# A change to a kernel

A Trainium2 kernel in raw Bass. Each change is traced through the code before it is run; then its result is given, and at the end why.

## The inputs

From the reference program:

~~~python
kernel_name = 'mk_flamingo_gated_d2_seqx_r8_606c4e'
~~~

The reference program's inputs, by name, type and shape:

~~~text
x: float32 [128, 64, 128]
ctx_1024: float32 [128, 64, 128]
mask_1x1xSxS2_ff0: float32 [1, 1, 64, 64]
mask_BxS2_bk1: bool [128, 64]
g_xattn: float32 [2]
g_ffn: float32 [2]
L0_xattn_Wq: float32 [128, 128]
L0_xattn_bq: float32 [128]
L0_xattn_Wk: float32 [128, 128]
L0_xattn_bk: float32 [128]
L0_xattn_Wv: float32 [128, 128]
L0_xattn_bv: float32 [128]
L0_xattn_Wo: float32 [128, 128]
L0_xattn_bo: float32 [128]
L0_ffn_router_w: float32 [8, 128]
L0_ffn_w_fc: float32 [8, 128, 512]
L0_ffn_b_fc: float32 [8, 512]
L0_ffn_w_proj: float32 [8, 512, 128]
L0_ffn_b_proj: float32 [8, 128]
L1_xattn_Wq: float32 [128, 128]
L1_xattn_bq: float32 [128]
L1_xattn_Wk: float32 [128, 128]
L1_xattn_bk: float32 [128]
L1_xattn_Wv: float32 [128, 128]
L1_xattn_bv: float32 [128]
L1_ffn_W1: float32 [512, 128]
L1_ffn_b1: float32 [512]
L1_ffn_W2: float32 [128, 512]
L1_ffn_b2: float32 [128]
~~~

## The kernel

This version passes the check below. Parts that the changes do not touch are left out, as marked.

~~~python
from contextlib import ExitStack
import concourse.bass as bass
from concourse import mybir
ALU = mybir.AluOpType
ACT = mybir.ActivationFunctionType
AX_X = mybir.AxisListType.X
F32 = mybir.dt.float32
F32R = mybir.dt.float32r
BF16 = mybir.dt.bfloat16
U8 = mybir.dt.uint8
U32 = mybir.dt.uint32
P = 128
BATCH, SEQ, DM = 128, 64, 128
NTOK = BATCH * SEQ
TILES = NTOK // P
QUAD = 4
SUPERS = TILES // QUAD
ST = QUAD * P
HEADS, DH = 16, 8
GROUPS = HEADS // 2
# ... lines 21 to 26 left out
EXPERTS = 8
REGION = NTOK + RT
ETILES = (2 * NTOK + EXPERTS * (RT - 1)) // RT
RW = DM + 4
SPARE = ETILES - 2 * NTOK // RT
PADDED = EXPERTS + SPARE
MAGIC = 12582912.0
HID = 512
CHUNKS = HID // P
CT = 2 * QUAD
NCH = TILES // CT
RING = 4
# ... lines 39 to 45 stand in the diff
    tokens_to, weights_to, ball, tables, ends = (g[n] for n in ("tokens_to", "weights_to", "ball", "tables", "ends"))
    wq, wk, wv, wo, bv, bo = (sb(f"a_{n}", [P, DM], F32) for n in ("wq", "wk", "wv", "wo", "bv", "bo"))
    bq, bk = (sb(f"a_{n}", [P, 1], F32) for n in ("bq", "bk"))
    mask = sb("a_mask", [P, SEQ], F32)
    ctx_in = sb("a_ctx_in", [P, CTX_RING, QUAD, DM], F32)
    diff1, var1, nmr = (sb(f"a_{n}", [P, TILES], F32) for n in ("diff1", "var1", "nmr"))
    xn = sb("a_xn", [P, 2, QUAD, DM], F32)
    xn_t = sb("a_xn_t", [P, ST], F32)
    ctx_t = sb("a_ctx_t", [P, ST], F32)
# ... lines 55 to 59 left out
    probs = sb("a_probs", [P, 4, HEADS, SEQ], F32)
    top = sb("a_top", [P, 4, HEADS], F32)
    probs_t = sb("a_probs_t", [P, 2, GROUPS, P], F32)
    rsum = sb("a_rsum", [P, HEADS], F32)
    heads = sb("a_heads", [P, HEADS, DH], F32)
    heads_t = sb("a_heads_t", [P, P], F32)
    gated = sb("a_gated", [P, QUAD, DM], F32)
    TE = [P, CT, EXPERTS]
    rw = sb("r_rw", [EXPERTS, DM], F32)
    rw_t = sb("r_rw_t", [P, EXPERTS], F32)
    bias_rows = sb("r_bias_rows", [EXPERTS * (CHUNKS + 1), P], F32)
# ... lines 71 to 73 left out
    mv = sb("r_mv", [P, TILES, 2], F32)
# ... lines 75 to 77 left out
    logits, work, order, earlier = (sb(f"r_{n}", TE, F32) for n in ("logits", "work", "order", "earlier"))
    hot = sb("r_hot", [P, 2, CT, EXPERTS], F32)
# ... lines 80 to 83 left out
    before, ones = (sb(f"r_{n}", [P, P], BF16) for n in ("before", "ones"))
    total, upto, resets = (sb(f"r_{n}", [P, EXPERTS, CT + 1], F32) for n in ("total", "upto", "resets"))
    base, count, ntile, tile_end, skip = (sb(f"r_{n}", [P, EXPERTS], F32)
# ... lines 87 to 90 left out
    wk1, wv1, bv1 = (sb(f"n_{n}", [P, DM], F32) for n in ("wk1", "wv1", "bv1"))
# ... lines 92 to 94 left out
    ps_s = ctx.enter_context(nc.psum_tensor("a_ps_s", [P, BANDS, 2, QUAD, SEQ], F32))
    ps_pt = [ctx.enter_context(nc.psum_tensor(f"a_ps_pt{j}", [P, 4, P], F32)) for j in range(2)]
    ps_1 = ctx.enter_context(nc.psum_tensor("a_ps_1", [P, QUAD, P], F32))
    ps_o = ctx.enter_context(nc.psum_tensor("a_ps_o", [P, 512], F32))
    x_in = [sem(f"x_in{n}") for n in range(len(X_LOADS))]
    raw_in = [sem(f"r_raw_in{u}") for u in range(2)]
    sent = [sem(f"r_sent{r}") for r in range(RING)]
    loaded = [sem(f"a_loaded{b}") for b in range(CTX_RING)]
    keys_out, values_out = ([sem(f"n_{n}_out{u}") for u in range(2)] for n in ("keys", "values"))
# ... lines 104 to 114 stand in the diff
     ids, ends_ready, table_step, tables_ready, padded) = (sem("r_" + n) for n in (
         "rw_in", "bias_in", "consts", "const_step", "resets_set", "mv_ready", "var2_ready", "rstd2_ready", "nmr2_ready", "row_ready",
         "x2t_ps", "x2t_sb", "l_ps", "l_sb", "small_ps", "small_sb", "hi_done", "lo_done", "weights_out", "first_pick",
         "second_pick", "ratio_ready", "cn_ps", "placed", "gate_set", "ids", "ends_ready", "table_step", "tables_ready",
         "padded"))
    (kv_in, k1_ps, k1_sb, v1_ps, v1_raw, v1_sb) = (sem("n_" + n) for n in (
        "kv_in", "k1_ps", "k1_sb", "v1_ps", "v1_raw", "v1_sb"))
    FIRST_OPS, SECOND_OPS, PLACE_OPS, GATE_OPS = 5, 8, 7, 4
    CONSTS = 10
# ... lines 124 to 132 stand in the diff
        return bank[:].rearrange("p a b -> p (a b)")
    def exps_of(t):
        return 2 * min(t + 1, TILES)
    def rows_sent(c):
        return 16 * 2 * CT * (c // RING + 1)
    def padding(eng, n, first):
        for columns, src in ((slice(0, DM), zeros[:].unsqueeze(1).broadcast_to([P, RT // P, DM])),
# ... lines 140 to 147 left out
    def _(sp):
        def load_x(n):
            first, end = X_LOADS[n]
            sp.dma_start(x_sb[:, first:end, :], x_view[:, first:end, :]).then_inc(x_in[n], 16)
        def load_ctx(n):
            if n >= CTX_RING:
                sp.wait_ge(ct_ps, n - CTX_RING + 1)
# ... lines 155 to 159 left out
        def store_values(v):
            sp.wait_ge(v1_sb, v + 1)
            sp.dma_start(g["values"][:, QUAD * v:QUAD * v + QUAD, :], values1[:, v % 2]).then_inc(values_out[v % 2], 16)
# ... lines 163 to 170 left out
        for n, name in enumerate(("g_xattn", "g_ffn")):
            sp.dma_start(tg[:, 2 * n:2 * n + 2], d[name].partition_broadcast(P)).then_inc(gates_in, 16)
        for dst, name in ((wv, "Wv"), (wo, "Wo")):
# ... lines 174 to 187 left out
        sp.dma_start(bias_rows[EXPERTS * CHUNKS:, :], d["L0_ffn_b_proj"]).then_inc(bias_in, 16)
# ... lines 189 to 226 left out
        sp.wait_ge(weights_out, 16 * EXPERTS)
# ... lines 228 to 231 left out
    def _(pool):
        pool.memset(ident[:], 0.0).then_inc(ident_step, 1)
# ... lines 234 to 239 left out
        for u in range(2):
            for r in range(2):
                column = vals[u][SEQ * r:SEQ * r + SEQ].rearrange("p t b (g w) -> p (t b g) w", w=2 * VW)
# ... lines 243 to 247 left out
        pool.tensor_scalar(bo[:], bo[:], tg[:, 0:1], None, ALU.mult).then_inc(bo_set, 1)
        pool.wait_ge(bo_set, 1)
        def routing_consts(nth):
# ... lines 251 to 263 left out
            if nth == 2:
                pool.iota(order[:], pattern=[[0, CT], [-1, EXPERTS]], base=EXPERTS, channel_multiplier=0,
# ... lines 266 to 268 left out
                pool.iota(base[:], pattern=[[REGION, EXPERTS]], base=0, channel_multiplier=0,
                          allow_small_or_imprecise_dtypes=True).then_inc(consts, 1)
                pool.iota(total[:, :, 0], pattern=[[REGION, EXPERTS]], base=0, channel_multiplier=0,
# ... lines 272 to 275 left out
                    pool.iota(every[:, :, k, DM], pattern=[[2 * P, RING * CT]], base=k, channel_multiplier=2,
                              allow_small_or_imprecise_dtypes=True).then_inc(ids, 1)
                    pool.memset(every[:, :, k, DM + 2:RW], 0.0).then_inc(ids, 1)
        for s in STEPS:
# ... lines 280 to 285 stand in the diff
                    if m == 0:
                        pool.wait_ge(consts, 2)
                    pool.tensor_tensor(rstd2[:, four], mv[:, four, 1], power[:, 0], ALU.add).then_inc(var2_ready, 1)
                    pool.wait_ge(var2_ready, m + 1)
                    pool.tensor_tensor(rstd2[:, four], rstd2[:, four], power[:, 1], ALU.pow).then_inc(rstd2_ready, 1)
                if there(t - 4, TILES) and j % 2:
                    pool.wait_ge(y_sb, t - 3)
                    if j == 1:
# ... lines 294 to 303 stand in the diff
                if j == 0 and s % 2 == 0 and RING <= c < NCH:
                    pool.wait_ge(sent[c % RING], rows_sent(c - RING))
                    pool.tensor_scalar(rows[:, c % RING, :, :, DM], rows[:, c % RING, :, :, DM],
                                       2.0 * P * CT * RING, 1.0, ALU.add, ALU.mult).then_inc(ids, 1)
# ... lines 308 to 321 left out
    @block.scalar
    def _(act):
        def spread_keys(n, heads_of):
# ... lines 325 to 335 stand in the diff
        def copy_context(n):
            act.wait_ge(ct_ps, n + 1)
            act.activation(ctx_t[:], flat(ps_1), ACT.Copy).then_inc(ct_sb, 1)
        def copy_x(n):
            act.wait_ge(xt_ps, n + 1)
            act.activation(xn_t[:], flat(ps_pt[0]), ACT.Copy).then_inc(xt_sb, 1)
        def queries(n):
            if n >= 2:
                act.wait_ge(s_ps, n * 2 - 2)
            act.wait_ge(q_ps, n + 1)
            act.activation(q_t[:, n % 2], flat(ps_pt[0]), ACT.Identity, bias=bq[:, 0:1], scale=DH ** -0.5)\
                .then_inc(q_sb, 1)
        def std(tiles, nth):
            act.wait_ge(var_ready, nth + 1)
# ... lines 350 to 356 stand in the diff
        act.wait_ge(k_ps, 1)
        spread_keys(0, (0, 1))
        copy_x(0)
# ... lines 360 to 376 stand in the diff
            act.activation(keys1[:, v % 2], band(1), ACT.Identity, bias=bk1[:, 0:1]).then_inc(k1_sb, 1)
# ... lines 378 to 387 stand in the diff
            for h in range(2):
                act.wait_ge(pt_ps, t * 2 - 3 + h)
# ... lines 390 to 396 stand in the diff
            if m // 2 >= RING:
                act.wait_ge(sent[r], rows_sent(m // 2 - RING))
            for k in ks:
                t2 = QUAD * m + k
                act.activation(rows[:, r, QUAD * (m % 2) + k, :, 0:DM],
                               x_sb[:, t2].unsqueeze(1).broadcast_to([P, 2, DM]), ACT.Identity,
                               bias=nmr2[:, t2:t2 + 1], scale=rstd2[:, t2:t2 + 1]).then_inc(row_ready, 1)
        def copy_small():
            act.wait_ge(small_ps, 2)
            act.activation(rw_t[:], ps_pt[0][:, 0, 0:EXPERTS], ACT.Copy).then_inc(small_sb, 1)
            act.activation(ball[:, :, 0:CHUNKS], ps_pt[0][:, 1, 0:EXPERTS * CHUNKS]
                           .rearrange("p (e a) -> p e a", e=EXPERTS), ACT.Copy).then_inc(small_sb, 1)
            act.activation(ball[:, :, CHUNKS], ps_pt[0][:, 1, EXPERTS * CHUNKS:EXPERTS * (CHUNKS + 1)], ACT.Copy)\
                .then_inc(small_sb, 1)
        def copy_x2(m):
# ... lines 412 to 414 left out
            act.activation(x2_t[:], ps_pt[0][:], ACT.Copy).then_inc(x2t_sb, 1)
        def high_parts(e):
# ... lines 417 to 420 left out
            act.activation(hi, raw[:, e % 2], ACT.Copy).then_inc(hi_done, 1)
# ... lines 422 to 424 left out
                act.wait_ge(gate_set, GATE_OPS * c)
            act.activation(ratio[:], diff[:], ACT.Exp).then_inc(ratio_ready, 1)
        for s in STEPS:
# ... lines 428 to 470 stand in the diff
        for e in range(1, EXPERTS, 2):
            padding_of(act, e)
    @block.tensor
    def _(pe):
        def scores(j, u):
            for t in range(2):
                for i in range(BANDS):
                    for b in range(2):
                        at = slice(P * (j + t) + SEQ * b, P * (j + t) + SEQ * b + SEQ)
                        quarter = slice(32 * i, 32 * i + 32)
                        mm = pe.matmul(ps_s[SEQ * b:SEQ * b + SEQ, i, t], q_t[quarter, u, at], spread[quarter, u, :, at],
                                       start=True, stop=True)
            return mm
        def transpose_context(n):
# ... lines 485 to 487 left out
            for k in range(QUAD):
                mm = pe.transpose(ps_1[:, k], ctx_in[:, n % CTX_RING, k, :], ident[:])
            mm.then_inc(ct_ps, 1)
        def transpose_x(n):
            pe.wait_ge(xn_ready, QUAD * n + QUAD)
            for k in range(QUAD):
                mm = pe.transpose(ps_pt[0][:, k], xn[:, n % 2, k, :], ident[:])
            mm.then_inc(xt_ps, 1)
        def keys(n):
            pe.wait_ge(ct_sb, n + 1)
            pe.matmul(flat(ps_1), wk[:], ctx_t[:], start=True, stop=True).then_inc(k_ps, 1)
        def queries(n):
            pe.wait_ge(xt_sb, n + 1)
            pe.matmul(flat(ps_pt[0]), wq[:], xn_t[:], start=True, stop=True).then_inc(q_ps, 1)
        def values(n):
            pe.wait_ge(k_sb, n * 4 + 4)
# ... lines 504 to 524 stand in the diff
        pe.wait_ge(k_in, 32)
        keys(0)
        transpose_x(0)
        pe.wait_ge(q_in, 32)
        queries(0)
        pe.wait_ge(w_in, 16 * 6)
        values(0)
        def small_transposes(t):
            pe.wait_ge(rw_in, 16)
            pe.wait_ge(bias_in, 32)
            rows_of_bias = EXPERTS * (CHUNKS + 1)
            pe.transpose(ps_pt[0][:, 0, 0:EXPERTS], rw[:], ident[0:EXPERTS, 0:EXPERTS]).then_inc(small_ps, 1)
            pe.transpose(ps_pt[0][:, 1, 0:rows_of_bias], bias_rows[:],
                         ident[0:rows_of_bias, 0:rows_of_bias]).then_inc(small_ps, 1)
        def transpose_x2(m):
# ... lines 540 to 542 left out
            for k in range(QUAD):
                mm = pe.transpose(ps_pt[0][:, k], rows[:, m // 2 % RING, QUAD * (m % 2) + k, 0, 0:DM], ident[:])
            mm.then_inc(x2t_ps, 1)
        def router(m):
# ... lines 547 to 549 left out
            for k in range(QUAD):
                at = LOGITS_AT + 32 * (m % 2) + EXPERTS * k
                mm = pe.matmul(ps_o[:, at:at + EXPERTS], x2_t[:, k], rw_t[:], start=True, stop=True)
            mm.then_inc(l_ps, 1)
        def counts(c):
            pe.wait_ge(second_pick, SECOND_OPS * c + SECOND_OPS)
            for at, sums in ((0, before), (1, ones)):
                mm = pe.matmul(ps_o[:, COUNTS_AT + 64 * at:COUNTS_AT + 64 * at + 64], sums[:],
                               chosen[:].rearrange("p t e -> p (t e)"), start=True, stop=True)
            mm.then_inc(cn_ps, 1)
        for s in STEPS:
            n, u, m = s + 1, s % 2, s - 2
            for j in range(QUAD):
                t = s * QUAD + j
                if there(t, TILES) and j % 2 == 0:
                    if j == 0:
                        pe.wait_ge(q_sb, s + 1)
                        pe.wait_ge(k_sb, s * 4 + 4)
# ... lines 568 to 578 stand in the diff
                        pe.wait_ge(placed, PLACE_OPS * min((s - 7) // 2, NCH - 1) + 2)
                    if s % 2 and there(c, NCH):
                        pe.wait_ge(l_sb, min(s - 3, SUPERS))
                        counts(c)
                    if there(s - 3, SUPERS):
                        router(s - 3)
                if there(t - 3, TILES):
                    pe.wait_ge(v_sb, (t - 3) // QUAD * 4 + 4)
                    pe.wait_ge(pt_sb, t * 2 - 4)
                    for gr in range(GROUPS):
                        for b in range(2):
                            cols = slice(2 * VW * gr, 2 * VW * gr + 2 * VW)
# ... lines 591 to 612 stand in the diff
                                              .rearrange("p j k -> p (j k)"), ident[:])
# ... lines 614 to 648 stand in the diff
        def row_stats(n):
            first, end = X_LOADS[n]
            dve.wait_ge(x_in[n], 16)
            for t in range(first, end):
                dve.bn_stats(stats[:, t], x_sb[:, t]).then_inc(stats1, 1)
        def variances(tiles, nth):
            mu, df, var = mean[:, tiles], diff1[:, tiles], var1[:, tiles]
            two = stats[:, tiles]
            dve.wait_ge(stats1, tiles.stop)
            dve.tensor_tensor(mu, two[:, :, 1], two[:, :, 4], ALU.add).then_inc(step1, 1)
            dve.tensor_tensor(df, two[:, :, 1], two[:, :, 4], ALU.subtract).then_inc(step1, 1)
# ... lines 660 to 675 left out
        def wide(x):
            return x.unsqueeze(2).broadcast_to(TE)
# ... lines 678 to 691 left out
        def second_choice(c):
# ... lines 693 to 702 left out
            dve.tensor_tensor(diff[:], best[:, 1], best[:, 0], ALU.subtract).then_inc(second_pick, 1)
# ... lines 704 to 734 left out
        def gates(c):
# ... lines 736 to 746 left out
            dve.tensor_scalar(rows[:, r, :, 0, DM + 1], inv[:], tg[:, 2:3], None, ALU.mult).then_inc(gate_set, 1)
# ... lines 748 to 761 left out
        def values(s):
            if s == 0:
                dve.wait_ge(ones_set, 4)
                dve.wait_ge(w_in, 16 * 6)
            dve.wait_ge(v_ps, s + 1)
            if s >= 2:
                dve.wait_ge(o_ps, (s - 1) * QUAD)
            for b in range(2):
                for r in range(2):
                    src = ps_1[SEQ * b:SEQ * b + SEQ].rearrange("p t (g r e) -> p t g r e", r=2, e=DH)
                    bias = bv[SEQ * b:SEQ * b + SEQ].rearrange("p (g r e) -> p g r e", r=2, e=DH)
                    out = vals[s % 2][SEQ * r:SEQ * r + SEQ, :, b].rearrange("p t (g w) -> p t g w", w=2 * VW)
                    dve.tensor_tensor(out[:, :, :, VW * r:VW * r + DH], src[:, :, :, r],
                                      bias[:, :, r].unsqueeze(1).broadcast_to([SEQ, QUAD, GROUPS, DH]),
                                      ALU.add).then_inc(v_sb, 1)
        def take_logits(m):
# ... lines 778 to 780 left out
            dve.tensor_copy(logits[:, QUAD * (m % 2):QUAD * (m % 2) + QUAD].rearrange("p t e -> p (t e)"),
                            ps_o[:, LOGITS_AT + 32 * (m % 2):LOGITS_AT + 32 * (m % 2) + 32]).then_inc(l_sb, 1)
        def row_offsets(m):
            four = slice(QUAD * m, QUAD * m + QUAD)
            dve.wait_ge(rstd2_ready, m + 1)
            dve.scalar_tensor_tensor(out=nmr2[:, four], in0=mv[:, four, 0], scalar=-1.0, in1=rstd2[:, four],
                                     op0=ALU.mult, op1=ALU.mult).then_inc(nmr2_ready, 1)
        def add_bias(n):
# ... lines 789 to 791 left out
            xs = x_sb[:, QUAD * n:QUAD * n + QUAD, :]
            dve.tensor_tensor(xs, xs, bo[:].unsqueeze(1).broadcast_to([P, QUAD, DM]), ALU.add).then_inc(bo_added, 1)
        def low_parts(e):
            dve.wait_ge(hi_done, e + 1)
            own_parts = parts[:, e % 2].rearrange("p (k w) n -> p k w n", w=2)
            dve.tensor_tensor(own_parts[:, :, 1], raw[:, e % 2], own_parts[:, :, 0].bitcast(F32), ALU.subtract)\
                .then_inc(lo_done, 1)
        for s in STEPS:
            for j in range(QUAD):
# ... lines 801 to 815 stand in the diff
                        dve.wait_ge(pt_ps, t * 2 - 6)
                    dve.tensor_tensor(probs[:, j].rearrange("p (i k) q -> p i k q", i=BANDS), ps_s[:, :, j % 2],
                                      mask[:].unsqueeze(1).unsqueeze(1).broadcast_to([P, BANDS, QUAD, SEQ]),
                                      ALU.subtract).then_inc(s_sb, 1)
                if there(t - 3, TILES):
                    dve.wait_ge(o_ps, t - 2)
                    if t - 3 >= 1:
                        dve.wait_ge(ot_ps, t - 3)
                    o = ps_o[:, 0:VB].rearrange("p (h w) -> p h w", w=VW)
                    dve.reciprocal(rsum[:], o[:, :, DH]).then_inc(rsum_ready, 1)
                c = (s - 5) // 2
                if j == 1 and there(s - 3, SUPERS):
                    take_logits(s - 3)
                if j == 1 and s % 2 and there(c, NCH):
                    take_counts(c)
                if there(t - 3, TILES):
# ... lines 832 to 839 stand in the diff
                    if j == 2:
                        gates(c)
                c = (s - 4) // 2
                if s % 2 == 0 and there(c, NCH):
                    if j == 1:
# ... lines 845 to 850 stand in the diff
                    add_bias(s + 1)
                if j == 3 and s % 2 and there(s // 2, EXPERTS):
                    low_parts(s // 2)
                if there(t, TILES):
                    dve.wait_ge(s_sb, t + 1)
                    dve.tensor_reduce(top[:, j], probs[:, j], AX_X, ALU.max).then_inc(top_ready, 1)
# ... lines 857 to 865 left out
                if v is not None:
                    if v == 0:
                        dve.wait_ge(kv_in, 64)
                    dve.wait_ge(v1_ps, v + 1)
                    if v >= 2:
                        dve.wait_ge(values_out[v % 2], 16 * (v // 2))
                    dve.tensor_tensor(values1[:, v % 2],
                                      band(2 + v % 2).rearrange("p (k c) -> p k c", c=DM),
                                      bv1[:].unsqueeze(1).broadcast_to([P, QUAD, DM]), ALU.add).then_inc(v1_raw, 1)
# ... lines 875 to 882 left out
        then(dve.tensor_tensor(count[:], total[:, :, 0], base[:], ALU.subtract))
        then(dve.tensor_scalar(ntile[:], count[:], 1.0 / RT, (RT - 1.0) / RT - 0.5 + 0.5 / RT, ALU.mult, ALU.add))
        then(dve.tensor_scalar(ntile[:], ntile[:], MAGIC, MAGIC, ALU.add, ALU.subtract))
# ... lines 886 to 890 left out
        for e in range(EXPERTS):
# ... lines 892 to 906 left out
def there(n, count):
    return not isinstance(n, int) or 0 <= n < count
# ... lines 909 to 915 left out
def layer1_attention(nc, ctx, d, g, sb, sem):
    x_sb, ident, tg = g["x_sb"], g["ident"], g["tanh_gates"]
# ... lines 918 to 931 left out
    mv = sb("c_mv", [P, TILES, 2], F32)
    std = sb("c_std", [P, TILES], F32)
    xn = sb("c_xn", [P, 2, QUAD, DM], F32)
    xn_t = sb("c_xn_t", [P, ST], F32)
    q = sb("c_q", [P, ST], F32)
    ntop = sb("c_ntop", [P, 2, QUAD], F32)
    probs = sb("c_probs", [P, 2, QUAD, P], F32)
# ... lines 939 to 941 left out
    def bank(name):
        return ctx.enter_context(nc.psum_tensor(name, [P, QUAD, P], F32))
    ps_x, ps_q, ps_pt, ps_w = (bank(f"c_ps_{n}") for n in ("x", "q", "pt", "w"))
    ps_s, ps_o = ([bank(f"c_ps_{n}{u}") for u in range(2)] for n in "so")
    two_in = [sem(f"c_two_in{n}") for n in range(len(TWO_LOADS))]
    k_in, m_in, v_in = ([sem(f"c_{n}_in{u}") for u in range(2)] for n in "kmv")
# ... lines 948 to 952 left out
    (w_in, q_in, mask_cast, consts, terms, wpeak_ready, wrows_ps, wboth_ready, wpeaks_ps,
# ... lines 954 to 956 left out
     pt_ps, pt_sb, o_ps, gain_ready, x_out, stats_out, warmed) = (sem("c_" + n) for n in names)
# ... lines 958 to 966 left out
    def _(sp):
# ... lines 968 to 976 left out
        def load_values(n):
            sp.dma_start(vals[:, n % 2], g["values"][:, n * QUAD:n * QUAD + QUAD, :]).then_inc(v_in[n % 2], 16)
# ... lines 979 to 997 left out
        for n in range(2, SUPERS + 1):
# ... lines 999 to 1002 left out
            if n > 2:
                sp.wait_ge(o_ps, n - 2)
                load_values(n - 1)
    @block.gpsimd
    def _(pool):
# ... lines 1008 to 1018 left out
        pool.memset(term_q[32:33, 0:SEQ], 1.0).then_inc(terms, 1)
        pool.memset(term_q[64:65, SEQ:P], 1.0).then_inc(terms, 1)
        def add_results(n):
# ... lines 1022 to 1024 left out
            pool.tensor_tensor(x_sb[:, tiles(n)], x_sb[:, tiles(n)], two[:, n, :, 0], ALU.add).then_inc(pool_added, 1)
        def normalise(n):
            pool.wait_ge(rstd_ready, batch_of[n] + 1)
            if n >= 2:
                pool.wait_ge(xt_ps, n - 1)
            pool.tensor_tensor(xn[:, n % 2], x_sb[:, tiles(n)], mv[:, tiles(n), 0:1].broadcast_to([P, QUAD, DM]),
                               ALU.subtract).then_inc(x_less, 1)
            pool.wait_ge(x_less, n + 1)
            pool.tensor_tensor(xn[:, n % 2], xn[:, n % 2], rstd[:, tiles(n)].unsqueeze(2).broadcast_to([P, QUAD, DM]),
                               ALU.mult).then_inc(xn_ready, 1)
# ... lines 1035 to 1045 left out
    def _(act):
        act.activation(warm[:], tg[:, 0:1], ACT.Square).then_inc(warmed, 1)
# ... lines 1048 to 1050 left out
        def roots(n):
            of = slice(BATCHES[n][0] * QUAD, BATCHES[n][1] * QUAD)
            act.wait_ge(mv_ready, BATCHES[n][1] * QUAD)
            act.activation(std[:, of], mv[:, of, 1], ACT.Sqrt, bias=eps[:, 0:1]).then_inc(std_ready, 1)
        def evict_x(n):
# ... lines 1056 to 1058 left out
            act.activation(xn_t[:], ps_x[:].rearrange("p a b -> p (a b)"), ACT.Copy).then_inc(xt_sb, 1)
        def evict_q(n):
# ... lines 1061 to 1063 left out
            act.activation(q[:], ps_q[:].rearrange("p a b -> p (a b)"), ACT.Identity, bias=bq[:, 0:1]).then_inc(q_sb, 1)
# ... lines 1065 to 1071 left out
        for n in range(2):
            act.activation(w[:, n], w[:, n], ACT.Identity, scale=winv[:, n:n + 1], bias=magic[:, 0:1]).then_inc(w_rounded, 1)
        evict_x(1)
        for s in range(SUPERS + 1):
            u = s % 2
            if s >= 1:
                act.wait_ge(pt_ps, s)
                if s >= 2:
                    act.wait_ge(o_ps, s - 1)
                act.activation(probs_t[:], ps_pt[:], ACT.Identity, scale=tg[:, 1:2]).then_inc(pt_sb, 1)
            if s + 1 < SUPERS:
                evict_q(s + 1)
            if s < SUPERS:
                act.wait_ge(top_ready, s + 1)
# ... lines 1086 to 1092 left out
            if s == 1:
                for n in range(2):
                    act.wait_ge(wt_ps, n + 1)
                    act.activation(wqt[:, n], ps_w[:], ACT.Identity, bias=magic[:, 1:2]).then_inc(wt_sb, 1)
# ... lines 1097 to 1100 left out
    def _(pe):
        def transpose_x(n):
# ... lines 1103 to 1105 left out
            for k in range(QUAD):
                mm = pe.transpose(ps_x[:, k], xn[:, n % 2, k], ident[:])
            mm.then_inc(xt_ps, 1)
        def queries(n):
            pe.wait_ge(xt_sb, n + 1)
            if n >= 1:
                pe.wait_ge(q_sb, n)
            pe.matmul(ps_q[:].rearrange("p a b -> p (a b)"), wq[:], xn_t[:], start=True, stop=True).then_inc(q_ps, 1)
        def scores(n):
# ... lines 1115 to 1120 left out
            for k in range(QUAD):
                tok = slice(P * k, P * k + P)
                pe.matmul(ps_s[u][:, k], q[:, tok], keys_t[:, u, tok], start=True, stop=False)
                mm = pe.matmul(ps_s[u][:, k], term_q[:], term_k[:, u, k].rearrange("p b k -> p (b k)"),
                               start=False, stop=True)
            mm.then_inc(s_ps, 1)
        pe.wait_ge(wpeak_ready, 2)
        pe.transpose(ps_w[0:2, 0, :], wpeak[:], ident[:]).then_inc(wrows_ps, 1)
        pe.wait_ge(wboth_ready, 1)
        pe.transpose(ps_w[:, 1, 0:2], wboth[:].broadcast_to([2, P]), ident[0:2, 0:2]).then_inc(wpeaks_ps, 1)
# ... lines 1131 to 1136 left out
        for s in range(SUPERS + 1):
            u = s % 2
            if s >= 1:
                pe.wait_ge(p_ready, s * 4)
                if s >= 2:
                    pe.wait_ge(pt_sb, s - 1)
                for k in range(QUAD):
                    mm = pe.transpose(ps_pt[:, k], probs[:, 1 - u, k], ident[:])
# ... lines 1145 to 1147 left out
            if s >= 1:
# ... lines 1149 to 1152 left out
                for k in range(QUAD):
                    mm = pe.matmul(ps_o[1 - u][:, k], probs_t[:, k], vals[:, 1 - u, k], start=True, stop=True)
# ... lines 1155 to 1159 left out
            if s == 1:
                for n in range(2):
# ... lines 1162 to 1164 left out
                    for c in range(CHUNKS):
                        mm = pe.transpose(ps_w[:, c], w[:, n, c], ident[:])
# ... lines 1167 to 1250 left out
def layer1_ffn(nc, ctx, d, g, sb, sem):
    x_sb, ident, tg = g["x_sb"], g["ident"], g["tanh_gates"]
    mean, rstd = g["mean"], g["rstd"]
    ROOMS = 4
# ... lines 1255 to 1261 left out
    both = sb("d_both", [2, 1], F32)
# ... lines 1263 to 1275 left out
        def then(ins, wait=True):
# ... lines 1277 to 1291 left out
    def bank(name):
        return ctx.enter_context(nc.psum_tensor(name, [P, CHUNKS, P], F32))
# ... lines 1294 to 1304 left out
     h_scale, x_less, b2_added, t_ready, c_ready, hq_ready, y_ps, x_out, stored, warmed) = (sem("d_" + n) for n in names)
# ... lines 1306 to 1321 left out
    def _(pool):
        def normalise(n):
            if n >= ROOMS:
                pool.wait_ge(xt_ps, n - ROOMS + 1)
            four = slice(n * QUAD, n * QUAD + QUAD)
            room = xq32[:, n % ROOMS]
            pool.tensor_tensor(room, x_sb[:, four, :], mean[:, four].unsqueeze(2).broadcast_to([P, QUAD, DM]),
                               ALU.subtract).then_inc(x_less, 1)
            pool.wait_ge(x_less, n + 1)
            pool.tensor_tensor(room, room, rstd[:, four].unsqueeze(2).broadcast_to([P, QUAD, DM]),
                               ALU.mult).then_inc(n_ready, 1)
# ... lines 1333 to 1389 left out
    def _(pe):
# ... lines 1391 to 1395 left out
        def transpose_x(n):
# ... lines 1397 to 1399 left out
            for k in range(QUAD):
                mm = pe.transpose(ps_x[:, k], xq32[:, n % ROOMS, k], ident[:])
# ... lines 1402 to 1415 left out
        for s in range(SUPERS):
# ... lines 1417 to 1419 left out
            for k in range(QUAD):
                for c in range(CHUNKS):
                    mm = pe.matmul(ps_y[s % 2][:, k], hq[:, s % 2, c, P * k:P * k + P], wqt[:, 1, c],
# ... lines 1423 to 1487 left out
def experts(nc, ctx, d, g, sb, sem):
    ident = g["ident"]
# ... lines 1490 to 1492 left out
    ROWS, SETS = 6, 3
# ... lines 1494 to 1502 left out
    ps_x = ctx.enter_context(nc.psum_tensor("e_ps_x", [P, NR, P], F32))
    ps_h = [ctx.enter_context(nc.psum_tensor(f"e_ps_h{n}", [P, RT], F32)) for n in range(CHUNKS)]
    ps_y = [ctx.enter_context(nc.psum_tensor(f"e_ps_y{n}", [P, RT], F32)) for n in range(2)]
    ps_r = ctx.enter_context(nc.psum_tensor("e_ps_r", [P, NR, P], F32))
    names = ("xt_ps", "xt_hi", "xt_lo", "h_ps", "h_sb", "h_hi", "h_lo", "h_used", "yt_sb", "yr_ps", "to_ready", "y_sb")
    (xt_ps, xt_hi, xt_lo, h_ps, h_sb, h_hi, h_lo, h_used, yt_sb, yr_ps, to_ready, y_sb) = (sem("e_" + n) for n in names)
# ... lines 1509 to 1511 left out
    with nc.Block() as block:
# ... lines 1513 to 1548 left out
        def _(act):
            for t in range(-2, ETILES + 1):
# ... lines 1551 to 1573 left out
                if there(last, ETILES):
# ... lines 1575 to 1577 left out
                    for r in range(NR):
                        act.activation(y[:, last % 2, r], ps_r[:, r], ACT.Copy,
                                       scale=rows_in[:, last % ROWS, r, DM + 1:DM + 2]).then_inc(y_sb, 1)
# ... lines 1581 to 1584 left out
        def _(pe):
            for t in range(-2, ETILES + 1):
# ... lines 1587 to 1608 left out
                for c in range(CHUNKS):
# ... lines 1610 to 1613 left out
                    if c == 0:
                        if there(m, ETILES):
# ... lines 1616 to 1618 left out
                            for r in range(NR):
                                mm = pe.transpose(ps_x[:, r], rows_in[:, m % ROWS, r, 0:DM], ident[:])
                            mm.then_inc(xt_ps, 1)
                        if there(last, ETILES):
# ... lines 1623 to 1625 left out
                            for r in range(NR):
                                mm = pe.transpose(ps_r[:, r], yt[:, P * r:P * r + P], ident[:])
# ... lines 1628 to 1656 left out
def scales_on_dve(dve, g, room, nth, tiles):
    stats, mean, rstd = (g[n][:, tiles] for n in ("stats", "mean", "rstd"))
# ... lines 1659 to 1681 left out
def flamingo(nc, d, stages=None):
    with ExitStack() as whole:
        g = {
            "x_sb": whole.enter_context(nc.sbuf_tensor("x_sb", [P, TILES, DM], F32)),
            "stats": whole.enter_context(nc.sbuf_tensor("stats", [P, TILES, 6], F32)),
            "mean": whole.enter_context(nc.sbuf_tensor("mean", [P, TILES], F32)),
            "rstd": whole.enter_context(nc.sbuf_tensor("rstd", [P, TILES], F32)),
            "ext": whole.enter_context(nc.sbuf_tensor("ext", [P, 2, TILES], F32)),
            "wscale": whole.enter_context(nc.sbuf_tensor("wscale", [P, 2], F32)),
            "ident": whole.enter_context(nc.sbuf_tensor("ident", [P, P], F32)),
            "tanh_gates": whole.enter_context(nc.sbuf_tensor("tanh_gates", [P, 4], F32)),
            "ball": whole.enter_context(nc.sbuf_tensor("ball", [P, EXPERTS, CHUNKS + 1], F32)),
            "tables": whole.enter_context(nc.sbuf_tensor("tables", [1, 2, ETILES], U32)),
            "ends": whole.enter_context(nc.sbuf_tensor("ends", [1, EXPERTS], U32)),
# ... lines 1696 to 1700 left out
        for group in stages or STAGES:
            with ExitStack() as shared:
                def sb(name, shape, dt):
                    return shared.enter_context(nc.sbuf_tensor(name, shape, dt))
                def sem(name):
                    group_sems.append(nc.alloc_semaphore(name=name))
                    return group_sems[-1]
# ... lines 1708 to 1733 left out
~~~

## The check

Each version is built for the chip and then run in the instruction-level simulator with its race detector on. The run must end, and the outputs must be finite and agree with the reference within bounds. A version can fail by a data race, a semaphore race, a deadlock, NaN or inf, wrong values, a read of memory that it has not written, or a refusal by the build. The simulator fills memory that was never written with NaN and refuses most reads of bytes that still belong to an earlier tile.

## Change 1, to the kernel above

~~~diff
--- before.py
+++ after.py
@@ -39,7 +39,7 @@
 CTX_RING = 4
 FIRST = 3 * QUAD
 X_LOADS = [(t, t + QUAD) for t in range(0, FIRST, QUAD)] + [(t, t + 13) for t in range(FIRST, TILES, 13)]
-LOGITS_AT, COUNTS_AT = 256, 320
+TURN_AT, LOGITS_AT, COUNTS_AT = 144, 272, 336
 def layer0(nc, ctx, d, g, sb, sem):
     x_sb, stats, ident, tg = g["x_sb"], g["stats"], g["ident"], g["tanh_gates"]
     mean, rstd = g["mean"], g["rstd"]
@@ -104,11 +104,11 @@
     (gates_in, q_in, k_in, w_in, ident_step, gates_ready, bq_set, own_set, stats1, step1, var_ready, std_ready,
      rstd_ready, nmr_ready, vals_set, ones_set, mask_set, bo_set, xn_ready, bo_added, xt_ps, ct_ps, xt_sb, ct_sb, q_ps,
      k_ps, q_sb, k_sb, v_ps, v_sb, s_ps, s_sb, top_ready, shifted, pt_ps, pt_sb, o_ps, rsum_ready, o_sb, ot_ps, ot_sb,
-     y_ps, y_sb, x_out, stats2) = (sem("a_" + n) for n in (
+     y_sb, x_out, stats2) = (sem("a_" + n) for n in (
          "gates_in", "q_in", "k_in", "w_in", "ident_step", "gates_ready", "bq_set", "own_set", "stats1", "step1",
          "var_ready", "std_ready", "rstd_ready", "nmr_ready", "vals_set", "ones_set", "mask_set", "bo_set", "xn_ready",
          "bo_added", "xt_ps", "ct_ps", "xt_sb", "ct_sb", "q_ps", "k_ps", "q_sb", "k_sb", "v_ps", "v_sb", "s_ps", "s_sb",
-         "top_ready", "shifted", "pt_ps", "pt_sb", "o_ps", "rsum_ready", "o_sb", "ot_ps", "ot_sb", "y_ps", "y_sb",
+         "top_ready", "shifted", "pt_ps", "pt_sb", "o_ps", "rsum_ready", "o_sb", "ot_ps", "ot_sb", "y_sb",
          "x_out", "stats2"))
     (rw_in, bias_in, consts, const_step, resets_set, mv_ready, var2_ready, rstd2_ready, nmr2_ready, row_ready, x2t_ps, x2t_sb, l_ps,
      l_sb, small_ps, small_sb, hi_done, lo_done, weights_out, first_pick, second_pick, ratio_ready, cn_ps, placed, gate_set,
@@ -124,9 +124,12 @@
     ctx_view = d["ctx_1024"].rearrange("(a b) s c -> (b s) a c", b=2)
     x_view = d["x"].rearrange("(a b) s c -> (b s) a c", b=2)
     STEPS = range(0, SUPERS + 6)
+    NEXT_SLOTS = (65, 66, 67, 69, 70, 71, 74, 75, 76, 78, 79, 80, 81, 82, 83, 84)
     SCATTER_LAG = 23
     def next_of(t):
-        return t - TILES - 1 if TILES < t <= TILES + SUPERS else None
+        return NEXT_SLOTS.index(t) if t in NEXT_SLOTS else None
+    context1 = (ctx_t, xn_t)
+    turn = ps_o[:, TURN_AT:TURN_AT + P]
     def band(i):
         return ps_s[:, i].rearrange("p t k q -> p (t k q)")
     def flat(bank):
@@ -280,6 +283,10 @@
             for j in range(QUAD):
                 t = s * QUAD + j
                 m = s - 2
+                if there(t, TILES):
+                    pool.wait_ge(top_ready, t + 1)
+                    pool.tensor_tensor(probs[:, j], probs[:, j], top[:, j].unsqueeze(2).broadcast_to([P, HEADS, SEQ]),
+                                       ALU.subtract).then_inc(shifted, 1)
                 if there(m, SUPERS) and j == 0:
                     four = slice(QUAD * m, QUAD * m + QUAD)
                     pool.wait_ge(mv_ready, QUAD * m + QUAD)
@@ -294,10 +301,6 @@
                         pool.wait_ge(bo_added, s)
                     xs = x_sb[:, t - 5:t - 3, :]
                     pool.tensor_tensor(xs, xs, gated[:, j - 1:j + 1], ALU.add).then_inc(x_out, 1)
-                if there(t, TILES):
-                    pool.wait_ge(top_ready, t + 1)
-                    pool.tensor_tensor(probs[:, j], probs[:, j], top[:, j].unsqueeze(2).broadcast_to([P, HEADS, SEQ]),
-                                       ALU.subtract).then_inc(shifted, 1)
                 if s == 1:
                     routing_consts(j)
                 c = s // 2 - 1
@@ -325,11 +328,11 @@
             for k in heads_of:
                 act.activation(spread[:, n % 2, k], flat(ps_1), ACT.Identity,
                                bias=own_bk[:, k:k + 1], scale=own[:, k:k + 1]).then_inc(k_sb, 1)
-        def normalise(n):
+        def normalise(n, ks):
             act.wait_ge(nmr_ready, 1 if n < FIRST // QUAD else 2)
             if n >= 2:
                 act.wait_ge(xt_ps, n - 1)
-            for k in range(QUAD):
+            for k in ks:
                 t = QUAD * n + k
                 act.activation(xn[:, n % 2, k], x_sb[:, t], ACT.Identity, bias=nmr[:, t:t + 1], scale=rstd[:, t:t + 1])\
                     .then_inc(xn_ready, 1)
@@ -350,7 +353,7 @@
             act.activation(var1[:, tiles], var1[:, tiles], ACT.Sqrt).then_inc(std_ready, 1)
         std(slice(0, FIRST), 0)
         copy_context(0)
-        normalise(0)
+        normalise(0, range(QUAD))
         act.wait_ge(q_in, 32)
         act.activation(bq[:], bq[:], ACT.Copy, scale=DH ** -0.5).then_inc(bq_set, 1)
         act.wait_ge(own_set, 2)
@@ -360,17 +363,21 @@
         spread_keys(0, (2, 3))
         act.wait_ge(bq_set, 1)
         queries(0)
-        normalise(1)
+        normalise(1, range(QUAD))
         act.wait_ge(gates_in, 32)
         act.activation(tg[:], tg[:], ACT.Tanh).then_inc(gates_ready, 1)
         act.wait_ge(gates_ready, 1)
         def tanh_values(v):
             act.wait_ge(v1_raw, v + 1)
             act.activation(values1[:, v % 2], values1[:, v % 2], ACT.Tanh).then_inc(v1_sb, 1)
+        def next_context(v):
+            act.wait_ge(ct_ps, SUPERS + v + 1)
+            if v >= 2:
+                act.wait_ge(v1_ps, v - 1)
+            else:
+                act.wait_ge(v_ps, SUPERS)
+            act.activation(context1[v % 2][:], band(0), ACT.Copy).then_inc(ct_sb, 1)
         def next_keys(v):
-            act.wait_ge(ct_ps, SUPERS + v + 1)
-            act.wait_ge(v1_ps, v) if v else act.wait_ge(v_ps, SUPERS)
-            act.activation(ctx_t[:], band(0), ACT.Copy).then_inc(ct_sb, 1)
             act.wait_ge(k1_ps, v + 1)
             if v >= 2:
                 act.wait_ge(keys_out[v % 2], 16 * (v // 2))
@@ -378,10 +385,11 @@
             if v:
                 tanh_values(v - 1)
         def gate(t, j):
-            act.wait_ge(y_ps, t - 3)
+            act.wait_ge(o_ps, t - 2)
+            act.wait_ge(o_sb, min(t - 2, TILES))
             if t - 4 >= 4:
                 act.wait_ge(x_out, t // 2 - 3)
-            act.activation(gated[:, j], ps_pt[1][:, 1, :], ACT.Identity, scale=tg[:, 0:1]).then_inc(y_sb, 1)
+            act.activation(gated[:, j], turn, ACT.Identity, scale=tg[:, 0:1]).then_inc(y_sb, 1)
         def exponentials(t, j):
             if t - 2 >= 2:
                 act.wait_ge(o_ps, t - 3)
@@ -390,7 +398,7 @@
                 act.activation(probs_t[:, j % 2, 4 * h:4 * h + 4, :], ps_pt[h][:], ACT.Exp).then_inc(pt_sb, 1)
         def copy_heads(t):
             act.wait_ge(ot_ps, t - 2)
-            act.activation(heads_t[:], ps_pt[1][:, 0, :], ACT.Copy).then_inc(ot_sb, 1)
+            act.activation(heads_t[:], turn, ACT.Copy).then_inc(ot_sb, 1)
         def token_rows(m, ks):
             act.wait_ge(nmr2_ready, m + 1)
             r = m // 2 % RING
@@ -428,43 +436,46 @@
             n, m = s + 1, s - 2
             for j in range(QUAD):
                 t = s * QUAD + j
-                if j == 0 and there(s + 2, SUPERS):
-                    normalise(s + 2)
-                if j == 2 and there(n, SUPERS):
-                    act.wait_ge(k_ps, n + 1)
-                    spread_keys(n, (0, 1))
-                if j == 3 and there(n, SUPERS):
-                    spread_keys(n, (2, 3))
                 if there(t - 4, TILES):
                     gate(t, j)
                 if there(t - 2, TILES):
                     exponentials(t, j)
                 if j == 0 and there(n, SUPERS):
-                    copy_x(n)
                     copy_context(n)
-                if j == 1 and there(n, SUPERS):
-                    queries(n)
                 if there(t - 3, TILES):
                     copy_heads(t)
+                if j == 0 and there(n, SUPERS):
+                    copy_x(n)
                 if j == 0 and s == 0:
                     std(slice(FIRST, TILES), 1)
-                if j == 1 and s % 2 and there(s // 2, EXPERTS):
+                if j == 0 and s % 2 and there(s // 2, EXPERTS):
                     high_parts(s // 2)
-                if j == 2 and s == 1:
+                if j == 0 and there(s + 2, SUPERS):
+                    normalise(s + 2, (0, 1))
+                if j == 1 and s == 1:
                     copy_small()
-                if j == 1 and there(m, SUPERS):
-                    token_rows(m, (0, 1))
+                if j == 1 and there(n, SUPERS):
+                    act.wait_ge(k_ps, n + 1)
+                    spread_keys(n, range(QUAD))
+                if j == 2 and there(n, SUPERS):
+                    queries(n)
                 if j == 2 and there(m, SUPERS):
-                    token_rows(m, (2, 3))
+                    token_rows(m, range(QUAD))
                 if j == 3 and there(m, SUPERS):
                     copy_x2(m)
                 c = (s - 4) // 2
                 if j == 3 and s % 2 == 0 and there(c, NCH):
                     second_weights(c)
+                if j == 3 and there(s + 2, SUPERS):
+                    normalise(s + 2, (2, 3))
+                if t == TILES:
+                    next_context(0)
                 v = next_of(t)
                 if v is not None:
                     if v == 0:
                         act.wait_ge(kv_in, 64)
+                    if v + 1 < SUPERS:
+                        next_context(v + 1)
                     next_keys(v)
         tanh_values(SUPERS - 1)
         act.wait_ge(ends_ready, 1)
@@ -504,21 +515,23 @@
             for k in range(QUAD):
                 mm = pe.matmul(ps_1[:, k], ctx_t[:, P * k:P * k + P], wv[:], start=True, stop=True)
             mm.then_inc(v_ps, 1)
-        def next_keys_values(v):
+        def next_context(v):
             n = SUPERS + v
             pe.wait_ge(loaded[n % CTX_RING], 16 * (n // CTX_RING) + 16)
             pe.wait_ge(ct_sb, n) if v else pe.wait_ge(s_sb, TILES)
             for k in range(QUAD):
                 mm = pe.transpose(band(0)[:, P * k:P * k + P], ctx_in[:, n % CTX_RING, k, :], ident[:])
             mm.then_inc(ct_ps, 1)
-            pe.wait_ge(ct_sb, n + 1)
+        def next_keys_values(v):
+            pe.wait_ge(ct_sb, SUPERS + v + 1)
             if v:
                 pe.wait_ge(k1_sb, v)
-            pe.matmul(band(1), wk1[:], ctx_t[:], start=True, stop=True).then_inc(k1_ps, 1)
+            pe.matmul(band(1), wk1[:], context1[v % 2][:], start=True, stop=True).then_inc(k1_ps, 1)
             if v >= 2:
                 pe.wait_ge(v1_raw, v - 1)
             for k in range(QUAD):
-                mm = pe.matmul(band(2 + v % 2)[:, P * k:P * k + P], ctx_t[:, P * k:P * k + P], wv1[:], start=True, stop=True)
+                mm = pe.matmul(band(2 + v % 2)[:, P * k:P * k + P], context1[v % 2][:, P * k:P * k + P], wv1[:],
+                               start=True, stop=True)
             mm.then_inc(v1_ps, 1)
         pe.wait_ge(ident_step, 2)
         transpose_context(0)
@@ -568,11 +581,11 @@
                     if t >= 2:
                         pe.wait_ge(s_sb, t)
                     scores(j, u).then_inc(s_ps, 1)
-                if there(t - 4, TILES):
-                    pe.wait_ge(ot_sb, t - 3)
-                    pe.matmul(ps_pt[1][:, 1, :], heads_t[:], wo[:], start=True, stop=True).then_inc(y_ps, 1)
                 if t - 4 >= 0:
                     pe.wait_ge(o_sb, min(t - 3, TILES))
+                    pe.wait_ge(ot_sb, min(t - 3, TILES))
+                if t - 5 >= 0:
+                    pe.wait_ge(y_sb, min(t - 4, TILES))
                 if j == 1:
                     c = (s - 5) // 2
                     if s >= 7:
@@ -591,22 +604,23 @@
                             mm = pe.matmul(ps_o[SEQ * b:SEQ * b + SEQ, cols],
                                            probs_t[:, (j + 1) % 2, gr, SEQ * b:SEQ * b + SEQ],
                                            vals[(t - 3) // QUAD % 2][:, (j + 1) % 4, b, cols], start=True, stop=True)
+                if there(t - 4, TILES):
+                    mm = pe.matmul(turn, heads_t[:], wo[:], start=True, stop=True)
+                if there(t - 3, TILES + 1):
                     mm.then_inc(o_ps, 1)
                 if there(t - 2, TILES):
                     pe.wait_ge(shifted, t - 1)
                     if t - 2 >= 1:
                         pe.wait_ge(pt_sb, t * 2 - 4)
-                    if j == 1 and there(n, SUPERS):
+                    if (j == 1 or t == 2) and there(n, SUPERS):
                         pe.wait_ge(xt_sb, n + 1)
-                    if j == 2 and there(n, SUPERS):
+                    if j == 2 and s == 1:
+                        pe.wait_ge(small_sb, 3)
+                    if j == 3 and there(n, SUPERS):
                         pe.wait_ge(q_sb, n + 1)
-                    if j == 3 and s == 1:
-                        pe.wait_ge(small_sb, 3)
                     if j == 0 and there(s - 3, SUPERS):
                         pe.wait_ge(x2t_sb, s - 2)
                     for h in range(2):
-                        if h == 1 and there(t - 4, TILES):
-                            pe.wait_ge(y_sb, t - 3)
                         for k in range(4):
                             mm = pe.transpose(ps_pt[h][:, k, :],
                                               probs[:, (j + 2) % 4, 8 * h + 2 * k:8 * h + 2 * k + 2]
@@ -614,35 +628,38 @@
                         mm.then_inc(pt_ps, 1)
                 if j == 0 and there(n, SUPERS):
                     transpose_context(n)
+                if j == 1 and there(n, SUPERS):
+                    keys(n)
+                if j == 3 and there(n, SUPERS):
+                    values(n)
+                if there(t - 3, TILES):
+                    if there(t - 4, TILES):
+                        pe.wait_ge(y_sb, t - 3)
+                    pe.wait_ge(o_sb, t - 2)
+                    pe.transpose(turn, heads[:].rearrange("p h e -> p (h e)"), ident[:]).then_inc(ot_ps, 1)
+                if j == 0 and there(n, SUPERS):
                     if t - 2 >= 0:
                         pe.wait_ge(pt_sb, t * 2 - 3)
                     else:
                         pe.wait_ge(q_sb, 1)
                     transpose_x(n)
-                if j == 1 and there(n, SUPERS):
-                    keys(n)
-                    if t - 2 >= 0:
-                        pe.wait_ge(pt_sb, t * 2 - 3)
-                    queries(n)
-                if j == 2 and s == 1:
+                if j == 1 and s == 1:
                     pe.wait_ge(pt_sb, t * 2 - 3)
                     small_transposes(t)
-                if j == 3 and there(n, SUPERS):
-                    values(n)
+                if j == 2 and there(n, SUPERS):
+                    pe.wait_ge(pt_sb, t * 2 - 3)
+                    queries(n)
                 if j == 3 and there(m, SUPERS):
                     pe.wait_ge(pt_sb, exps_of(t - 2) - 1)
                     transpose_x2(m)
-                if there(t - 3, TILES):
-                    pe.wait_ge(pt_sb, exps_of(t - 2))
-                    if there(t - 4, TILES):
-                        pe.wait_ge(y_sb, t - 3)
-                    pe.wait_ge(o_sb, t - 2)
-                    pe.transpose(ps_pt[1][:, 0, :], heads[:].rearrange("p h e -> p (h e)"), ident[:])\
-                        .then_inc(ot_ps, 1)
+                if t == TILES:
+                    next_context(0)
                 v = next_of(t)
                 if v is not None:
                     if v == 0:
                         pe.wait_ge(kv_in, 64)
+                    if v + 1 < SUPERS:
+                        next_context(v + 1)
                     next_keys_values(v)
     @block.vector
     def _(dve):
@@ -801,15 +818,7 @@
                 t = s * QUAD + j
                 if j == 0 and there(s, SUPERS):
                     values(s)
-                if there(t - 5, TILES) and j % 2 == 0:
-                    dve.wait_ge(x_out, t // 2 - 2)
-                    for k in range(2):
-                        dve.bn_stats(stats[:, t - 6 + k], x_sb[:, t - 6 + k]).then_inc(stats2, 1)
                 m = s - 2
-                if j == 0 and there(m, SUPERS):
-                    dve.wait_ge(stats2, QUAD * m + QUAD)
-                    for k in range(QUAD):
-                        dve.bn_aggr(mv[:, QUAD * m + k], stats[:, QUAD * m + k]).then_inc(mv_ready, 1)
                 if there(t, TILES):
                     dve.wait_ge(s_ps, s * 2 + j // 2 + 1)
                     if t >= 4:
@@ -832,8 +841,14 @@
                     dve.wait_ge(rsum_ready, t - 2)
                     dve.tensor_tensor(heads[:], o[:, :, 0:DH], rsum[:].unsqueeze(2).broadcast_to([P, HEADS, DH]),
                                       ALU.mult).then_inc(o_sb, 1)
-                if j == 1 and there(m, SUPERS):
-                    row_offsets(m)
+                if there(t - 5, TILES) and j % 2 == 0:
+                    dve.wait_ge(x_out, t // 2 - 2)
+                    for k in range(2):
+                        dve.bn_stats(stats[:, t - 6 + k], x_sb[:, t - 6 + k]).then_inc(stats2, 1)
+                if j == 0 and there(m, SUPERS):
+                    dve.wait_ge(stats2, QUAD * m + QUAD)
+                    for k in range(QUAD):
+                        dve.bn_aggr(mv[:, QUAD * m + k], stats[:, QUAD * m + k]).then_inc(mv_ready, 1)
                 if s % 2 and there(c, NCH):
                     if j == 1:
                         places(c)
@@ -845,6 +860,8 @@
                         first_choice(c)
                     if j == 2:
                         second_choice(c)
+                if j == 1 and there(m, SUPERS):
+                    row_offsets(m)
                 if j == 2 and s == 0:
                     add_bias(0)
                 if j == 3 and there(s + 1, SUPERS):
~~~

### Trace

1. Hunks in order.
- Constants: `TURN_AT` 144, logits 272, counts 336 in `ps_o`.
- `y_ps` is removed.
- New: `NEXT_SLOTS`, `context1 = (ctx_t, xn_t)`, `turn = ps_o[:, 144:272]`.
- Pool: the `shifted` subtract moves to the top of the trip.
- ACT: `normalise` splits; `next_context` splits off; `gate` and `copy_heads` read `turn`; `gate` waits on `o_ps`, `o_sb`; the loop is reordered.
- PE: `next_context` splits off; the Wo matmul and heads transpose write `turn`; `o_ps` gets one more increment; the `ps_pt` waits move.
- DVE: `bn_stats`, `bn_aggr`, `row_offsets` move later.

2. Layout. TILES 64, SUPERS 16, t runs 0..87, so slot 84 is reached, and `NEXT_SLOTS` has 16 entries. With VW = DH+1 = 9 (its line is left out; `o[:, :, DH]` is the sum column), outputs fill columns 0..143. `turn` is 144..271, logits 272..335, counts 336..463, within 512. `ps_o` is one bank. The Trainium skill, PSUM page, states that two engines in one bank and quadrant collide even on disjoint columns, so every ACT, DVE and PE access to `ps_o` needs an order.

3. `o_ps` count. At t=3 `mm` is the last PV matmul: value 1. At t=4..66 it is the Wo matmul: value t-2. At t=67 only the Wo matmul runs: 65. The Trainium skill, TensorE page, states that matmuls end in program order, so the increment covers PV too. `gate(67)` waits for 65, which is reached.

4. `ps_o` within trip t.
- PE PV and Wo writes follow `o_sb >= t-3`, `ot_sb >= t-3`, `y_sb >= t-4`: DVE heads, ACT `copy_heads` and `gate` of t-1 are complete.
- DVE reciprocal and heads follow `o_ps >= t-2`; heads gives `o_sb = t-2`.
- ACT `gate` waits `o_ps >= t-2`, `o_sb >= min(t-2, 64)`, gives `y_sb = t-3`.
- PE transpose into `turn` waits `y_sb >= t-3`, `o_sb >= t-2`, gives `ot_ps = t-2`.
- `copy_heads` waits `ot_ps >= t-2`. It rewrites `heads_t`, read by the Wo matmul before that transpose.
The chain is serial for t ≤ 66.

5. `take_logits` and `take_counts` (j==1) stand between the reciprocal and the heads multiply, so for t ≤ 66 `o_sb` comes from a later DVE instruction than those reads. Does the tail hold? At t=67 `gate` waits `o_sb >= 64`, given at t=66, j=2; DVE has no `ps_o` read at j=2 or 3 in the printed lines. At t=69 (s=17, j=1) PE waits `ot_sb >= 64`, `y_sb >= 64` before `counts(6)` and `router(14)`; `gate(67)` gives `y_sb = 64`. `take_logits(14)` follows the router through waits that are left out. ACT is finished with the bank by then.

6. `ps_pt[0]`, ACT order against PE order. ACT runs `exponentials(t)` (pt_sb reaches 2t-3 at h=0), then the copy.
- j=0: `transpose_x(n)` waits `pt_sb >= 2t-3`; at t=0 `q_sb >= 1`. Probs transposes at j=1 wait `xt_sb >= n+1`; at s=0 t=1 has none, and `t == 2` carries the wait.
- j=1, s=1: `small_transposes` after `pt_sb >= 7`; j=2 waits `small_sb >= 3`.
- j=2: `queries(n)` after `pt_sb >= 2t-3`; j=3 waits `q_sb >= n+1`.
- j=3: `transpose_x2` after `exps_of(t-2)-1`; j=0 waits `x2t_sb >= s-2`.
`ps_pt[1]` is now used only by probs, guarded by `pt_sb >= 2t-4`. The removed `y_sb` wait at h==1 guarded the old Wo slot only.

7. Deadlock in a steady trip? At j=0 ACT: gate, exps, `copy_context`, `copy_heads`, `copy_x`. PE: Wo, probs transposes, `transpose_context`, heads transpose, `transpose_x`. Each ACT wait on a PE step is on one whose own waits on ACT are on earlier ACT steps. At j=1 `keys(n)` needs `ct_sb = n+1` from j=0; `spread_keys` gives `k_sb = 4n+4` before `values(n)` at j=3. `normalise(n)` is issued at step n-2 in halves; the count 4n+4 is complete at j=3 of that step, before `transpose_x(n)` at step n-1. Its wait `xt_ps >= n-1` = s+1 is met by `transpose_x(s+1)` at j=0 (value s+2). At s=0, `normalise(2)` needs only `nmr_ready >= 1`; `normalise(3)` at s=1 follows `std(…, 1)`.

8. `ps_1`: `transpose_context(n)` at j=0 against DVE `values(s)`: its waits are left out and its place relative to `values` is unchanged. `spread[:, n%2]` is now written at j=1 after `k_ps >= n+1`; the readers `scores` of step s-1 precede `keys(n)` on PE. `q_t` keeps its `s_ps` wait. `xn_t`: `copy_x(n)` waits `xt_ps >= n+1`, from a transpose after `queries(n-1)`. `spread`, `q_t` and `xn_t` are ordered through PE completion.

9. Pool and DVE. Pool at j=0: subtract waits `top_ready >= t+1`, then `mv_ready`. DVE at t runs `bn_stats` (waits `x_out >= t//2-2`, from Pool at t-1: t=6 needs 1, given at t=5), `bn_aggr`, then the max reduce. No cycle. At j=1 DVE `row_offsets` waits `rstd2_ready` from Pool j=0, available before Pool waits on `top_ready` of j=1. Pool's `x_out` add at t waits `y_sb >= t-3`; `gate(t)` needs `o_sb` from DVE t, which comes before that trip's later waits. `stats2 >= 4m+4` at t=4m+8: trips 6, 8, … give 2 each, t=8 gives 4. At m=15, t=68 passes `there(63)`: 64. `token_rows` at j=2 follows `nmr2_ready` from j=1.

10. Tail contexts. `ct_ps`, `ct_sb` stand at 16 after n=15. At t=64 PE `next_context(0)` waits `s_sb >= 64` and `loaded`; ACT waits `ct_ps >= 17`, `v_ps >= 16` and copies into `ctx_t`. At t=65 PE `next_context(1)` waits `ct_sb >= 17` before rewriting band 0; ACT waits `ct_ps >= 18`, writes `xn_t`. Last reader of `xn_t` is `queries(15)` at s=14, j=2, before `values(15)`, so `v_ps >= 16` covers it. For v ≥ 2, `v1_ps >= v-1` is `next_keys_values(v-2)`, the last reader of that buffer, issued one slot earlier. `next_keys_values(v)` waits `ct_sb >= 17+v`. PE runs one context ahead, which needs `load_ctx(16+v+1)`: its wait `ct_ps >= n-3` is met earlier; the SP order of loads and stores is left out. Bands 0..3 are separate banks (2·4·64 fp32 = 2 KiB each). DVE uses the same `next_of`; `v1_raw >= v-1` and `k1_sb >= v` come from earlier slots.

11. Tail interplay. At t=64, ACT's `next_context(0)` comes last in its trip and PE's needs only DVE `s_sb` from t=63. At t=65, 66 PE's heads transpose precedes the context work, as `copy_heads` does on ACT. `high_parts` moves to j=0 and `low_parts` stays at j=3; its waits are left out. Operands: ACT reads fp32 PSUM, the transpose writes a 128-column fp32 slice inside one bank, all groups are `start=True, stop=True`, so cleared bits harm nothing.

12. Weighing. No printed line shows a fault. The riskiest new access is ACT's `gate` reading `turn` in the bank that DVE reads and PE writes; `act.wait_ge(o_sb, min(t - 2, TILES))` closes it against DVE, and `pe.wait_ge(y_sb, min(t - 4, TILES))` against the router and PV writes. The forecast is a pass, with residual risk in the SP order and a bank conflict around `take_logits`.

Verdict before the run: it passes the check (chance of passing: 70 in 100).

### Result

The version passed the check. It also gave the right result on a Trainium2 chip.

## Why change 1 passed

A near version failed with a data race:

~~~text
PsumBankConflict: PSUM bank conflict (core 0): DVE READ(a_ps_o) and the earlier Activation READ(a_ps_o) both use PSUM bank 7, partitions 0-31, and nothing orders them: the earlier instruction is Activation instruction #36 and engine DVE is only synchronized with Activation instructions through #33.
Prior Instruction I-1147 : ACT Activation wait:S[a_o_ps]>=2 out=[dt.float32@a_gated_set:[[512, 128], [1, 128]]] in=[dt.float32@a_ps_o_set+144:[[512, 128], [1, 128]], 0, dt.float32@tanh_gates_set:[[4, 128], [1, 1]], 0] func=ActivationFunctionType.Identity  update:S[a_y_sb]++1
[cut]
~~~

From that version to this one:

~~~diff
--- before.py
+++ after.py
@@ -387,4 +387,5 @@
         def gate(t, j):
             act.wait_ge(o_ps, t - 2)
+            act.wait_ge(o_sb, min(t - 2, TILES))
             if t - 4 >= 4:
                 act.wait_ge(x_out, t // 2 - 3)
@@ -628,4 +629,8 @@
                 if j == 0 and there(n, SUPERS):
                     transpose_context(n)
+                if j == 1 and there(n, SUPERS):
+                    keys(n)
+                if j == 3 and there(n, SUPERS):
+                    values(n)
                 if there(t - 3, TILES):
                     if there(t - 4, TILES):
@@ -639,6 +644,4 @@
                         pe.wait_ge(q_sb, 1)
                     transpose_x(n)
-                if j == 1 and there(n, SUPERS):
-                    keys(n)
                 if j == 1 and s == 1:
                     pe.wait_ge(pt_sb, t * 2 - 3)
@@ -647,6 +650,4 @@
                     pe.wait_ge(pt_sb, t * 2 - 3)
                     queries(n)
-                if j == 3 and there(n, SUPERS):
-                    values(n)
                 if j == 3 and there(m, SUPERS):
                     pe.wait_ge(pt_sb, exps_of(t - 2) - 1)
~~~

The change moves the Wo result into `turn`, columns 144..271 of `ps_o`, the bank that DVE reads for `rsum` and `heads`. Before it, `gate` read `ps_pt[1][:, 1, :]`, a separate bank, and needed no order against those reads. Now `gate(t)` and DVE's reciprocal are released by the same count, `o_ps >= t - 2`. The rule is from the Trainium skill, "PSUM — Partial Sum Buffer": two engines must not use one bank and quadrant at once, reads against reads and disjoint columns included. The message applies the same rule.

`act.wait_ge(o_sb, min(t - 2, TILES))` holds `gate` until the `heads` multiply of trip t has finished. In the other direction, DVE's reads of trip t+1 need `o_ps >= t - 1`, which PE gives only after `y_sb >= t - 3`, the increment of `gate(t)`.

The near version lacks the `o_sb` wait. I-1147 waits only `a_o_ps >= 2`, reads `a_ps_o` at +144 and writes `a_gated`: that is `gate` at t = 4. The DVE read is not printed; it is likely the reciprocal of that trip, released by the same value 2. On a chip the page gives `PSUM_COLLISION` and wrong reads if the two overlap; no chip run of the near version is shown.

The trace in hindsight. Step 4 decided it; step 12 named the very wait that the near version lacks.

False details, none changing the outcome:
- Step 5, "no `ps_o` read at j=2 or 3": at t = 66, j = 2, the reciprocal and `heads` multiply read it, giving `o_sb` = 64; t = 67 has none.
- Step 7, "met by `transpose_x(s+1)`": `xt_ps` reaches s+1 at `transpose_x(s)`.
- Step 7, "needs only `nmr_ready >= 1`": `normalise(2)` also waits `xt_ps >= 1`.
- Step 11, "needs only DVE `s_sb` from t=63": PE's `next_context(0)` also waits on `loaded[n % CTX_RING]`, as step 10 says.

Step 2 guessed VW = 9; steps 5, 8, 10 and 11 rested on left-out waits or SP order. The pass shows no deadlock in the SP order and no reported conflict around `take_logits`.

To carry over. When a change moves a PSUM result into spare columns of a bank that another engine already reads, check that each reader of the moved result is ordered against that engine in both directions. Two readers that wait on the same PE semaphore value are not ordered with each other by that wait.
